# A change to a kernel

A Trainium2 kernel in raw Bass. Each change is traced through the code before it is run; then its result is given, and at the end why.

## The inputs

From the reference program:

~~~python
kernel_name = 'mk_adj_resnorm_d2_adj_r2_8f942a'
_drawn_inputs = setup_inputs
def setup_inputs(seed: int=0):
    np.random.seed(seed)
    _w = jnp.asarray
    def _rec_inputs():
        import jax
        import jax.numpy as jnp
        _gk = jax.random.key(seed)
        x = -0.000929 + 1 * jax.random.normal(jax.random.fold_in(_gk, 1), (8192, 128), jnp.float32)
        _a = jax.random.bernoulli(jax.random.fold_in(_gk, 2), 0.000244141, (8192, 8192))
        _a = jnp.logical_or(_a, jnp.swapaxes(_a, -1, -2))
        _a = jnp.logical_or(_a, jnp.eye(8192, dtype=bool))
        _af = _a.astype(jnp.float32)
        adj = _af
        return (x, adj)
    x, adj = _rec_inputs()
    def _L0_gnn_setup():
        import jax, jax.numpy as jnp
        import numpy as np
        N = 4096
        F_IN = 128
        H = 2
        DH = 64
        NEG = -1000000000.0
        key = jax.random.key(seed)
        k1, k2, k3, k4, k5 = jax.random.split(key, 5)
        node_features = jax.random.normal(k1, (N, F_IN), dtype=jnp.float32)
        adj = (jax.random.uniform(k2, (N, N)) < 32.0 / N).astype(jnp.float32)
        adj = jnp.maximum(adj, jnp.eye(N, dtype=jnp.float32))
        W = jax.random.normal(k3, (H, F_IN, DH), dtype=jnp.float32) * 0.1
        a_self = jax.random.normal(k4, (H, DH), dtype=jnp.float32) * 0.1
        a_neigh = jax.random.normal(k5, (H, DH), dtype=jnp.float32) * 0.1
        bias = jnp.zeros((H * DH,), dtype=jnp.float32)
        return {'node_features': node_features, 'adj_matrix': adj, 'W': W, 'a_self': a_self, 'a_neigh': a_neigh, 'bias': bias}
    _L0_gnn_all = _L0_gnn_setup()
    _L0_gnn_in = {k: v for k, v in _L0_gnn_all.items() if k in ('W', 'a_self', 'a_neigh', 'bias')}
    del _L0_gnn_all
    def _L1_gnn_setup():
        import jax, jax.numpy as jnp
        import numpy as np
        N, D = (4096, 128)
        EDGE_PROB = 0.005
        COS_EPS = 1e-08
        key = jax.random.key(seed)
        kx, ka = jax.random.split(key)
        x = jax.random.normal(kx, (N, D), dtype=jnp.float32)
        adj = (jax.random.uniform(ka, (N, N)) < EDGE_PROB).astype(jnp.float32)
        return {'t': jnp.float32(0.0), 'x': x, 'adj': adj, 'alpha': jnp.float32(0.5), 'beta': jnp.float32(1.0)}
    _L1_gnn_all = _L1_gnn_setup()
    _L1_gnn_in = {k: v for k, v in _L1_gnn_all.items() if k in ('t', 'alpha', 'beta')}
    del _L1_gnn_all
    return {'x': x, 'adj': adj, 'L0_gnn_W': _L0_gnn_in['W'], 'L0_gnn_a_self': _L0_gnn_in['a_self'], 'L0_gnn_a_neigh': _L0_gnn_in['a_neigh'], 'L0_gnn_bias': _L0_gnn_in['bias'], 'L1_gnn_t': _L1_gnn_in['t'], 'L1_gnn_alpha': _L1_gnn_in['alpha'], 'L1_gnn_beta': _L1_gnn_in['beta']}
def setup_inputs(seed=0):
    import zlib
    import numpy as np
    out = dict(_drawn_inputs(seed))
    spreads = {'L0_gnn_bias': (0.0, 0.1)}
    factors = {}
    for name, (base, spread) in spreads.items():
        noise = np.random.default_rng([zlib.crc32(name.encode()), seed]).standard_normal(out[name].shape)
        drawn = base * np.exp(spread * noise) if base else spread * noise
        out[name] = jnp.asarray(drawn.astype(out[name].dtype))
    for name, factor in factors.items():
        out[name] = (out[name] * factor).astype(out[name].dtype)
    return out
~~~

## The kernel

This version passes the check below. Parts that the changes do not touch are left out, as marked.

~~~python
from contextlib import ExitStack
import concourse.bass as bass
from concourse import mybir
from concourse.alu_op_type import AluOpType as ALU
ACT = mybir.ActivationFunctionType
F32 = mybir.dt.float32
F16 = mybir.dt.float16
I32 = mybir.dt.int32
U32 = mybir.dt.uint32
BF16 = mybir.dt.bfloat16
AX_X = mybir.AxisListType.X
RMAX = bass.bass_isa.ReduceOp.max
P = 128
LN_EPS = 1e-5
NORM_FLOOR = 1e-8
SPLIT = 4096.0
def graph_layers_kernel(nc, x, adj, W, a_self, a_neigh, bias, t_in, alpha, beta, out):
    N, D = x.shape
    H, _, DH = W.shape
    NT = N // P
    GB = 4
    GW = GB * P
    NG = N // GW
    CJ = 4
# ... lines 25 to 27 left out
    RING = 4
    CYC = CJ * RING
    TURNS = NT // CYC
    WC = D + H
    VC = 3 * WC + 1
    XC = 2 * D + 2
    DC = 2 * D
    AC = DC + D + 1
    AHEAD = 3
    SB = 4
    NE = 4
    NH = 4
    QT = 4
    NQ = NT // QT
    BITS = 16
    WPT = P // BITS
    NW = NT * WPT
    LEVELS = 3
    SLOTS = 16
    ROW = D + 2
    OWN_ABS, OWN_IS, OWN_LIST = ROW, ROW + 1, ROW + 2 + SLOTS
    OWN = OWN_LIST + SLOTS
    LISTED = OWN - ROW
    THIRDS = 3
    SIZES = (4, 8, SLOTS)
    PARTS = 16
    NDQ = 4
    LINKS0 = 52
    LINKS1 = 12
    LINKS_A, LINKS_B = 17, 8
# ... lines 58 to 60 left out
    scratch = nc.dram_tensor("scratch_rows", (N, ROW), F32, kind="Internal").ap()
    scratch_groups = scratch.rearrange("(g b p) f -> g p b f", b=GB, p=P)
    scratch_own = nc.dram_tensor("scratch_own", (N, OWN), F32, kind="Internal").ap()
# ... lines 64 to 66 left out
    with ExitStack() as ctx:
        def sb(name, shape, dt):
            return ctx.enter_context(nc.sbuf_tensor(name, shape, dt))
        def sem(name):
            return ctx.enter_context(nc.semaphore(name))
        psum = ctx.enter_context(nc.psum_tensor("psum", [P, 8, 512], F32))
# ... lines 73 to 76 left out
        TABLE = NT * (VC + 1) // 2
        arena = sb("arena", [P, TABLE + N], F32)
# ... lines 79 to 82 left out
        V = arena[:, 0:TABLE].bitcast(BF16).rearrange("p (t c) -> p t c", c=VC + 1)
# ... lines 84 to 86 left out
        QUAD_ROWS = QT * SLOTS * ROW
# ... lines 88 to 91 left out
        def carve(n, dt=F32):
            at[0] += n
            assert at[0] <= NH * GW // 2 and 2 * QUAD_ROWS <= TABLE + N and NT * ROW == QUAD_ROWS
            piece = listing[:, at[0] - n:at[0]]
            return piece if dt == F32 else piece.bitcast(dt)
# ... lines 97 to 109 left out
        G = wide[:].rearrange("p (t c) -> p t c", c=WC)
        xsplit = wide[:].bitcast(F16)[:, 0:NT * XC].rearrange("p (t c) -> p t c", c=XC)
        PROD = SLOTS * D
        prod = [wide[:, i * PROD:(i + 1) * PROD].rearrange("p (s d) -> p s d", d=D) for i in range(2)]
        DIAG = QT * SLOTS // PARTS * P
# ... lines 115 to 117 left out
        SL = QT * (SLOTS + 1)
# ... lines 119 to 151 left out
        longest = sb("longest", [P, NT + 1], F32)
        most = psum[:, 7, 0:NT + 1]
        steps = sb("steps", [P, NT + 1], I32)
        due = sb("due", [P, NT], F32)
        due_i = sb("due_i", [P, NT], I32)
# ... lines 157 to 224 left out
        dx_hi_ready = sem("dx_hi_ready")
# ... lines 226 to 250 left out
        own_in = [[sem(f"own_in{i}_{b}") for b in range(QT)] for i in range(THIRDS)]
        rows_clear = sem("rows_clear")
        own_ix_ready = sem("own_ix_ready")
        cos_ready = sem("cos_ready")
# ... lines 255 to 267 left out
        def by_size(engine, q, quad):
            taken = engine.value_load(steps[0:1, bass.ds(q * QT, 1)], min_val=1, max_val=SLOTS)
            def choose(sizes):
                if len(sizes) == 1:
                    quad(sizes[0])
                else:
                    with engine.If(taken > sizes[0]):
                        choose(sizes[1:])
                    with engine.Else():
                        quad(sizes[0])
            choose(SIZES)
            engine.nop()
        block = ctx.enter_context(nc.Block())
        @block.sync
        def _(sp):
# ... lines 283 to 291 left out
            def load_chunks(slots, turns, freed):
                with sp.Fori(0, NG) as g:
                    with sp.Fori(0, turns) as turn:
                        for s, slot in enumerate(slots):
                            sp.wait_ge(chunk_free, (g * turns + turn) * len(slots) + s + freed)
                            sp.dma_start(slot, adj_chunks[g, turn * len(slots) + s]).then_inc(chunk_in[s], 16)
            load_chunks(ring0, TURNS0, 1)
            sp.wait_ge(chosen, 1)
            dense = sp.value_load(steps[0:1, NT:NT + 1], min_val=0, max_val=1)
            with sp.If(dense > 0):
                for b in range(THIRDS * QT):
                    sp.wait_ge(own_in[b // QT][b % QT], 16)
                load_chunks([ring[:, s] for s in range(RING)], TURNS, LOADS0 * RING0 + RING0 - RING + 1)
            with sp.Else():
                with sp.Fori(0, NQ // THIRDS) as q3:
                    for third in range(THIRDS):
                        sp.wait_ge(g_stored[third], (q3 + 1) * QT * 16)
                        sp.sem_inc(g_out_free, 1)
                sp.wait_ge(g_stored[0], (NQ // THIRDS + 1) * QT * 16)
                sp.sem_inc(g_out_free, 1)
            sp.nop()
        @block.gpsimd
        def _(pool):
            pool.memset(mhalf[:], -0.5).then_inc(consts, 1)
            pool.memset(ones16[:], 1.0).then_inc(consts, 1)
            pool.memset(zeros[:], 0.0).then_inc(consts, 1)
            pool.memset(ident[:], 0.0).then_inc(consts, 1)
            pool.wait_ge(consts, 4)
            pool.affine_select(out=ident[:], in_=ident[:], compare_op=ALU.not_equal, fill=1.0, base=0,
                               pattern=[[-1, P]], channel_multiplier=1).then_inc(consts, 1)
            pool.memset(bits[:], 0.0).then_inc(consts, 1)
            for r in range(BITS):
                pool.wait_ge(consts, 6 + r)
                pool.affine_select(out=bits[:], in_=bits[:], compare_op=ALU.not_equal, fill=float(2 ** r), base=-r,
                                   pattern=[[-BITS, WPT]], channel_multiplier=1).then_inc(consts, 1)
            pool.iota(due_i[:], pattern=[[P, NT]], base=1, channel_multiplier=1).then_inc(ids_ready, 1)
            with pool.Fori(0, NG) as g:
                tiles = bass.ds(g * GB, GB)
                pool.wait_ge(var_ready, g + 1)
                pool.tensor_tensor(rstd, var, mhalf[:, 0:GB], ALU.pow).then_inc(rstd_ready, 1)
                pool.tensor_tensor(dis[:, tiles], deg[:, tiles], mhalf[:, 0:GB], ALU.pow).then_inc(dis_ready, 1)
                pool.wait_ge(norm_in, g + 1)
                pool.tensor_tensor(rnorm[:, tiles], norm2[:, tiles], mhalf[:, 0:GB], ALU.pow).then_inc(norm_pow, 1)
            for third in range(2):
                pool.memset(rows[third][:, :, 1:, :], 0.0).then_inc(rows_clear, 1)
            pool.wait_ge(rows_clear, 2)
            def gather_own(q, third):
                pool.wait_ge(own_ix_ready, q + 1)
                pool.sem_inc(pool_wait_carrier, 1)
                for b in range(QT):
                    pool.indirect_dma_start(
                        own[third][:, b, :], None, scratch_own,
                        bass.IndirectOffsetOnAxis(ap=own_ix[:, third, b:b + 1], axis=0)).then_inc(own_in[third][b], 16)
            pool.wait_ge(rows_stored, 2 * 16 * NG)
            pool.wait_ge(lists_stored, 16 * NG + 1)
            for q in range(THIRDS):
                gather_own(q, q)
            pool.wait_ge(chosen, 1)
            dense = pool.value_load(steps[0:1, NT:NT + 1], min_val=0, max_val=1)
            with pool.If(dense > 0):
                for b in range(THIRDS * QT):
                    pool.wait_ge(own_in[b // QT][b % QT], 16)
                with pool.Fori(0, NQ // 2) as q2:
                    for b in range(2):
                        tiles = bass.ds((q2 * 2 + b) * QT, QT)
                        pool.wait_ge(unit_ps, q2 * 2 + 1)
                        pool.tensor_tensor(unit_f[b], nodes[:, tiles, 0:D],
                                           rnorm[:, tiles].unsqueeze(2).broadcast_to([P, QT, D]),
                                           ALU.mult).then_inc(unit_f32, 1)
                with pool.Fori(0, NG) as g:
                    pool.wait_ge(var_ready, g + NG + 1)
                    pool.tensor_tensor(rstd, var, mhalf[:, 0:GB], ALU.pow).then_inc(rstd_ready, 1)
                    pool.wait_ge(out_ready, g + 1)
                    pool.dma_start(out_groups[g], tb[:]).then_inc(stored, 16)
                    pool.wait_ge(stored, g * 16 + 16)
                    pool.sem_inc(row_free, 1)
                pool.wait_ge(stored, 16 * NG)
            with pool.Else():
                def gather(q, third, turn):
                    for b in range(QT):
                        def take_from(s):
                            pool.indirect_dma_start(
                                rows[third][:, b, s, :], None, scratch,
                                bass.IndirectOffsetOnAxis(ap=own[third][:, b, OWN_LIST + s:OWN_LIST + s + 1].bitcast(U32),
                                                          axis=0)).then_inc(gathered[third], 16)
                            if s + 1 < SLOTS:
                                with pool.If(taken > s + 1):
                                    take_from(s + 1)
                        taken = pool.value_load(steps[0:1, bass.ds(q * QT + b, 1)], min_val=1, max_val=SLOTS)
                        pool.wait_ge(own_in[third][b], (turn + 1) * 16)
                        pool.sem_inc(pool_wait_carrier, 1)
                        take_from(0)
                        pool.nop()
                def near_pow(q):
                    pool.wait_ge(g_var, q + 1)
                    pool.tensor_tensor(rstd, var, mhalf[:, 0:GB], ALU.pow).then_inc(g_rstd, 1)
                def store(q, third):
                    pool.wait_ge(g_out, q + 1)
                    pool.sem_inc(pool_wait_carrier, 1)
                    for b in range(QT):
                        pool.indirect_dma_start(
                            out, bass.IndirectOffsetOnAxis(ap=store_ix[:, third, b:b + 1], axis=0),
                            result[third][:, b, :], None).then_inc(g_stored[third], 16)
                def pool_step(q, third, turn):
                    near_pow(q)
                    gather_own(q + THIRDS, third)
                    gather(q + THIRDS, third, turn)
                    store(q, third)
                gather(0, 0, 0)
                gather(1, 1, 0)
                pool.wait_ge(total32_ps, 1)
                gather(2, 2, 0)
                STEADY = (NQ - THIRDS) // THIRDS
                with pool.Fori(0, STEADY) as q3:
                    for third in range(THIRDS):
                        pool_step(q3 * THIRDS + third, third, q3 + 1)
                for q in range(STEADY * THIRDS, NQ):
                    if q + THIRDS < NQ:
                        pool_step(q, q % THIRDS, q // THIRDS + 1)
                    else:
                        near_pow(q)
                        store(q, q % THIRDS)
            pool.nop()
        @block.scalar
        def _(act):
            with act.Fori(0, NQ // 4) as q4:
                for k in range(2):
                    act.wait_ge(h_ps, q4 * 4 + k * 2 + 1)
                    for b in range(2):
                        act.wait_ge(xT_ps, q4 * 4 + k * 2 + b + 1)
                        act.activation(xT[:, k * 2 + b, :], psum[:, k * 6 + b, :], ACT.Copy).then_inc(xT_sb, 1)
            act.wait_ge(scal_ready, 1)
            act.activation(c0, neg_abs, ACT.Exp).then_inc(scal_exp, 1)
            act.activation(sig, alpha_t, ACT.Exp, scale=-1.0).then_inc(scal_exp, 1)
            act.wait_ge(negmax_ready, 1)
            for h in range(H):
                act.activation(G[:, :, D + h], G[:, :, D + h], ACT.Exp, bias=negmax[:, h:h + 1]).then_inc(e_ready, 1)
            def high(k):
                tiles = slice(k * CJ, (k + 1) * CJ)
                act.wait_ge(eh_ready, k + 1)
                act.activation(V[:, tiles, 0:WC], G[:, tiles, :], ACT.Copy).then_inc(part_hi, 1)
            high(0)
            for k in range(NT // CJ):
                if k + 1 < NT // CJ:
                    high(k + 1)
                tiles = slice(k * CJ, (k + 1) * CJ)
                act.wait_ge(rest1, k + 1)
                act.activation(V[:, tiles, WC:2 * WC], G[:, tiles, :], ACT.Copy).then_inc(part_mid, 1)
            with act.Fori(0, NG) as g:
                tiles = bass.ds(g * GB, GB)
                act.wait_ge(words_used, g + 1)
                for b in range(GB):
                    act.wait_ge(sums_ready, g * GB + b + 1)
                    act.activation(words[:, b, 0:NW], psum[:, GB + b, 0:NW], ACT.Copy).then_inc(words_free, 1)
                act.wait_ge(elu_in, g + 1)
                act.activation(tb[:], tb[:], ACT.Exp).then_inc(elu_exp, 1)
                act.wait_ge(rows_ready, g + 1)
                act.dma_start(scratch_groups[g], nodes[:, tiles, :]).then_inc(rows_stored, 16)
                act.dma_start(own_groups[g][:, :, 0:ROW], nodes[:, tiles, :]).then_inc(rows_stored, 16)
                act.wait_ge(lists_ready, g + 1)
                act.dma_start(own_groups[g][:, :, ROW:OWN], lists).then_inc(lists_stored, 16)
            act.wait_ge(chosen, 1)
            dense = act.value_load(steps[0:1, NT:NT + 1], min_val=0, max_val=1)
            def exp_scores(bank, n):
                act.wait_ge(score_ps, n + 1)
                act.activation(psum[:, GB + bank, :], psum[:, GB + bank, :], ACT.Exp, bias=neg_abs,
                               scale=beta_scale).then_inc(score_exp, 1)
            with act.If(dense > 0):
                with act.Fori(0, NQ) as q:
                    tiles = bass.ds(q * QT, QT)
                    act.activation(xsplit[:, tiles, 0:D], nodes[:, tiles, 0:D], ACT.Copy,
                                   scale=SPLIT).then_inc(x1_hi, 1)
                with act.Fori(0, NQ // 2) as q2:
                    for b in range(2):
                        q = q2 * 2 + b
                        act.wait_ge(dx_f32, q + 1)
                        act.activation(dx[:, bass.ds(q * QT, QT), 0:D], dx_f[b][:], ACT.Copy,
                                       scale=SPLIT).then_inc(dx_hi_ready, 1)
                        act.wait_ge(unit_ps, q + 2)
                        act.activation(unit_hi[:, bass.ds(q * QT * P, QT * P)], psum[:, GB + b, :], ACT.Copy,
                                       scale=SPLIT).then_inc(unit_hi_ready, 1)
                exp_scores(0, 0)
                with act.Fori(0, NG) as g:
                    with act.Fori(0, TURNS) as turn:
                        base = act.snap((g * TURNS + turn) * CYC)
                        for k in range(CYC):
                            exp_scores((k + 1) % SB, base + k + 1)
                            act.wait_ge(edge_ready, base + k + 2)
                            act.wait_ge(split_free, base + k + 1)
                            act.activation(edge_hi[:, k % NH, :], edge[:, k % NE, :], ACT.Copy).then_inc(hi_ready, 1)
                    act.wait_ge(diff_summed, g + 2)
                    act.wait_ge(u_free, g + 1)
                    act.activation(u[:, :, 0:D + 1], acc[:, :, DC:AC], ACT.Copy).then_inc(att_copied, 1)
            with act.Else():
                def near_weights(q, third, size):
                    act.wait_ge(cos_ready, q + 1)
                    act.activation(weight[:, :, 0:size + 1], cosine[:, :, 0:size + 1], ACT.Exp, bias=neg_abs,
                                   scale=beta_t).then_inc(cos_exp, 1)
                    act.wait_ge(coef_ready, q + 1)
                    for d in range(PARTS):
                        act.wait_ge(diag_used, q * PARTS + d + 1)
                        for k in range(QT * size // PARTS):
                            b, s = divmod(d * (QT * size // PARTS) + k, size)
                            last = act.activation(diag[d % NDQ][:, k, :], ident[:], ACT.Copy,
                                                  scale=coef[third][:, b, 1 + s:2 + s])
                        last.then_inc(diag_ready, 1)
                with act.Fori(0, NQ // THIRDS) as q3:
                    for third in range(THIRDS):
                        by_size(act, q3 * THIRDS + third, lambda size: near_weights(q3 * THIRDS + third, third, size))
                by_size(act, NQ - 1, lambda size: near_weights(NQ - 1, 0, size))
            act.nop()
        @block.tensor
        def _(pe):
            pe.sem_inc(chunk_free, RING0)
            pe.sem_inc(sums_free, GB)
            pe.sem_inc(words_free, GB)
            pe.sem_inc(diag_used, NDQ)
            pe.sem_inc(near_read, THIRDS)
            pe.sem_inc(g_out_free, THIRDS)
            pe.sem_inc(lists_stored, 1)
            pe.sem_inc(split_free, NH)
            pe.sem_inc(h_ps, 3)
            for start in (unit_ps, unit_ready, dx_ready, diff_summed, att_copied, edge_ready, lo_ready, row_free,
                          words_used):
                pe.sem_inc(start, 1)
            pe.wait_ge(consts, 6 + BITS)
            pe.wait_ge(wx_ready, 1)
            def turn_x(q2):
                pe.wait_ge(x_in[q2 // 2], 16)
                for b in range(2):
                    for t in range(QT):
                        last = nc.tensor.transpose(psum[:, q2 % 2 * 6 + b, t * P:(t + 1) * P],
                                                   nodes[:, (q2 * 2 + b) * QT + t, 0:D], ident[:])
                    last.then_inc(xT_ps, 1)
            turn_x(0)
            for q2 in range(NQ // 2):
                if q2 + 1 < NQ // 2:
                    turn_x(q2 + 1)
                if q2:
                    pe.wait_ge(h_sb, q2 * 2)
                for b in range(2):
                    pe.wait_ge(xT_sb, q2 * 2 + b + 1)
                    for t in range(QT):
                        c = (t % 2) * 256
                        last = nc.tensor.matmul(psum[:, 2 + 2 * b + t // 2, c:c + WC],
                                                xT[:, q2 % 2 * 2 + b, t * P:(t + 1) * P], Wx[:], start=True, stop=True)
                    last.then_inc(h_ps, 1)
            pe.wait_ge(h_sb, NQ)
            def turn_and_spread(columns, n, turned, spread, done):
                nc.tensor.transpose(psum[0:n, 6, 0:P], columns, ident[:]).then_inc(turned, 1)
                pe.wait_ge(peaks_ready, spread)
                nc.tensor.matmul(psum[:, 7, 0:n], ones_k[0:n, :], peaks[0:n, 0:n], start=True, stop=True).then_inc(done, 1)
            pe.wait_ge(smax_ready, 1)
            turn_and_spread(smax, H, smax_turned, 1, gmax_ready)
            def sweep(bank, cols, first):
                return nc.tensor.matmul(psum[:, bank, 0:cols], zeros[:, 0:P], zeros[:, 0:cols],
                                        start=first, stop=not first, skip_group_check=True)
            def neighbour_sums(g, turn, first, end):
                for s in range(RING0):
                    pe.wait_ge(table_ready, turn * RING0 + s + 1)
                    pe.wait_ge(chunk_in[s], (g * TURNS0 + turn + 1) * 16)
                    for b in range(GB):
                        if first and s == 0:
                            pe.wait_ge(sums_free, g * GB + b + 1)
                            pe.wait_ge(words_free, g * GB + b + 1)
                        for t in range(CJ):
                            adj_ji = ring0_bf[s][:, t, b * P:(b + 1) * P, 1]
                            nc.tensor.matmul(psum[:, b, 0:VC], adj_ji, V[:, (turn * RING0 + s) * CJ + t, 0:VC],
                                             start=first and s == 0 and t == 0,
                                             stop=end and s == RING0 - 1 and t == CJ - 1, skip_group_check=True)
                            last = nc.tensor.matmul(psum[:, GB + b, bass.ds(((turn * RING0 + s) * CJ + t) * WPT, WPT)],
                                                    adj_ji, bits[:], start=True, stop=True, skip_group_check=True)
                        if end and s == RING0 - 1:
                            if b == GB - 1:
                                last.then_inc(chunk_free, 1)
                                last = sweep(b, 1, False)
                            last.then_inc(sums_ready, 1)
                        elif b == GB - 1:
                            last.then_inc(chunk_free, 1)
            with pe.Fori(0, NG) as g:
                neighbour_sums(g, 0, True, False)
                for turn in range(1, TURNS0):
                    neighbour_sums(g, turn, False, turn == TURNS0 - 1)
            pe.wait_ge(counted, 1)
            turn_and_spread(longest[:], NT + 1, counts_turned, 2, counts_max)
            pe.wait_ge(chosen, 1)
            dense = pe.value_load(steps[0:1, NT:NT + 1], min_val=0, max_val=1)
            with pe.If(dense > 0):
                pe.wait_ge(x1_lo, NG)
                pe.wait_ge(sums_free, NG * GB + GB)
                sweep(0, D, True)
                with pe.Fori(0, NQ) as q:
                    for t in range(QT):
                        for part in (0, D + 1):
                            nc.tensor.matmul(psum[:, 0, 0:D], ones16[:], xsplit[:, q * QT + t, part:part + D],
                                             start=False, stop=False, skip_group_check=True)
                sweep(0, D, False).then_inc(total_ps, 1)
                with pe.Fori(0, NQ // 2) as q2:
                    pe.wait_ge(unit_ready, q2 * 2 + 1)
                    for b in range(2):
                        pe.wait_ge(unit_f32, q2 * 2 + b + 1)
                        for t in range(QT):
                            last = nc.tensor.transpose(psum[:, GB + b, t * P:(t + 1) * P], unit_f[b][:, t, :], ident[:])
                        last.then_inc(unit_ps, 1)
                pe.wait_ge(unit_ready, NQ + 1)
                pe.wait_ge(dx_ready, NQ + 1)
                pe.wait_ge(total_read, 1)
                def scores(bank, tile, group):
                    hi_j, lo_j = (part[:, bass.ds(tile * P, P)] for part in (unit_hi, unit_lo))
                    hi_i, lo_i = (part[:, bass.ds(group * GW, GW)] for part in (unit_hi, unit_lo))
                    nc.tensor.matmul(psum[:, GB + bank, :], hi_j, hi_i, start=True, stop=False)
                    nc.tensor.matmul(psum[:, GB + bank, :], hi_j, lo_i, start=False, stop=False)
                    nc.tensor.matmul(psum[:, GB + bank, :], lo_j, hi_i, start=False, stop=True).then_inc(score_ps, 1)
                for n in range(AHEAD):
                    scores(n, n, 0)
                with pe.Fori(0, NG) as g:
                    pe.wait_ge(diff_summed, g + 1)
                    pe.wait_ge(att_copied, g + 1)
                    for b in range(GB):
                        sweep(b, AC, True)
                    with pe.Fori(0, TURNS) as turn:
                        base = pe.snap((g * TURNS + turn) * CYC)
                        next_turn = pe.snap((turn + 1) % TURNS)
                        next_group = pe.snap((g + (turn + 1) // TURNS) % NG)
                        for s in range(RING):
                            pe.wait_ge(chunk_in[s], (g * TURNS + turn + LOADS0 + 1) * 16)
                            for t in range(CJ):
                                k = s * CJ + t
                                pe.wait_ge(edge_ready, base + k + 1)
                                if k + AHEAD < CYC:
                                    scores((k + AHEAD) % SB, turn * CYC + k + AHEAD, g)
                                else:
                                    scores((k + AHEAD) % SB, next_turn * CYC + k + AHEAD - CYC, next_group)
                                j = turn * CYC + k
# ... lines 626 to 652 left out
                def near_sums(q, third, size):
                    pe.wait_ge(near_read, q + 1)
                    for d in range(PARTS):
                        pe.wait_ge(diag_ready, q * PARTS + d + 1)
                        for k in range(QT * size // PARTS):
                            b, s = divmod(d * (QT * size // PARTS) + k, size)
                            last = nc.tensor.matmul(psum[:, third, b * D:(b + 1) * D], diag[d % NDQ][:, k, :],
                                                    rows[third][:, b, s, 0:D], start=s == 0, stop=s == size - 1)
                        last.then_inc(diag_used, 1)
# ... lines 662 to 667 left out
        def _(dve):
            v = nc.vector
            class Chain:
                def __init__(self, sem):
                    self.sem, self.base, self.n = sem, 0, 0
                def start(self, base):
                    self.base, self.n = base, 0
                def __call__(self, ins, settle=False):
                    self.n += 1
                    ins.then_inc(self.sem, 1)
                    dve.wait_ge(self.sem, self.base + self.n)
                    if settle:
                        settled()
            def settled():
                dve.sem_inc(wait_carrier, 1)
            link = Chain(dve_chain)
            def per_tile(ap):
                return ap.unsqueeze(2).broadcast_to([P, GB, D])
            def all_tiles(ap):
                return ap.unsqueeze(1).broadcast_to([P, GB, D])
# ... lines 688 to 708 left out
            def over_partitions(n, turned):
                dve.wait_ge(turned, 1)
                link(v.tensor_reduce(peak[0:n], psum[0:n, 6, 0:P], AX_X, ALU.max))
                v.tensor_scalar(peaks[0:n, 0:n], ident[0:n, 0:n], peak[0:n], None, ALU.mult).then_inc(peaks_ready, 1)
# ... lines 713 to 716 left out
            def times_e(k):
                tiles = slice(k * CJ, (k + 1) * CJ)
                h_view = G[:, tiles, 0:D].rearrange("p t (h d) -> p t h d", h=H)
                v.tensor_tensor(h_view, h_view, G[:, tiles, D:WC].unsqueeze(3).broadcast_to([P, CJ, H, DH]),
                                ALU.mult).then_inc(eh_ready, 1)
            def rest_of(k):
                tiles = slice(k * CJ, (k + 1) * CJ)
                dve.wait_ge(part_hi, k + 1)
                v.tensor_tensor(G[:, tiles, :], G[:, tiles, :], V[:, tiles, 0:WC], ALU.subtract).then_inc(rest1, 1)
            def part_low(k):
                tiles = slice(k * CJ, (k + 1) * CJ)
                dve.wait_ge(part_mid, k + 1)
                v.tensor_tensor(V[:, tiles, 2 * WC:3 * WC], G[:, tiles, :], V[:, tiles, WC:2 * WC],
                                ALU.subtract).then_inc(table_ready, 1)
# ... lines 731 to 747 left out
            FIRST = link.n
            def centre(y, link, done):
                link(v.tensor_reduce(mean, y, AX_X, ALU.add))
                link(v.tensor_scalar(mean, mean, -1.0 / D, None, ALU.mult))
                link(v.tensor_tensor(ta[:], y, per_tile(mean), ALU.add))
                link(v.tensor_tensor(tb[:], ta[:], ta[:], ALU.mult))
                link(v.tensor_reduce(ss, tb[:], AX_X, ALU.add))
                v.tensor_scalar(var, ss, 1.0 / D, LN_EPS, ALU.mult, ALU.add).then_inc(done, 1)
# ... lines 756 to 826 left out
            def counts_deg(tiles):
                return degree[:, tiles]
# ... lines 829 to 848 left out
                        v.scalar_tensor_tensor(out=dx[:, tiles, D:DC], in0=dx_f[b][:], scalar=SPLIT, in1=dx[:, tiles, 0:D],
                                               op0=ALU.mult, op1=ALU.subtract).then_inc(dx_ready, 1)
                        dve.wait_ge(unit_hi_ready, q + 1)
                        v.scalar_tensor_tensor(out=unit_lo[:, cols], in0=psum[:, GB + b, :], scalar=SPLIT,
                                               in1=unit_hi[:, cols], op0=ALU.mult,
                                               op1=ALU.subtract).then_inc(unit_ready, 1)
                dve.wait_ge(total_ps, 1)
                v.tensor_scalar(total_bc[:], psum[:, 0, 0:D], c0, None, ALU.mult).then_inc(total_read, 1)
                dve.wait_ge(total_read, 1)
                dve.wait_ge(unit_ready, NQ + 1)
                dve.sem_inc(u_free, 1)
                link1 = Chain(dve_chain1)
                with dve.Fori(0, NG) as g:
                    with dve.Fori(0, TURNS) as turn:
                        base = dve.snap((g * TURNS + turn) * CYC)
                        def masked(k):
                            if k % CJ == 0:
                                dve.wait_ge(chunk_in[k // CJ], (g * TURNS + turn + LOADS0 + 1) * 16)
                            if k == 0 or k >= NE:
                                dve.wait_ge(lo_ready, base + max(k - NE + 1, 0) + 1)
                            dve.wait_ge(score_exp, base + k + 1)
                            v.scalar_tensor_tensor(out=edge[:, k % NE, :], in0=psum[:, GB + k % SB, :], scalar=c0,
                                                   in1=ring[:, k // CJ, k % CJ, :], op0=ALU.subtract,
                                                   op1=ALU.mult).then_inc(edge_ready, 1)
                        masked(0)
                        for k in range(CYC):
                            if k + 1 < CYC:
                                masked(k + 1)
                            dve.wait_ge(hi_ready, base + k + 1)
                            v.tensor_tensor(edge_lo[:, k % NH, :], edge[:, k % NE, :], edge_hi[:, k % NH, :],
                                            ALU.subtract).then_inc(lo_ready, 1)
                    link1.start(dve.snap(g * LINKS1))
                    tiles = bass.ds(g * GB, GB)
                    dve.wait_ge(acc_ready, g + 1)
                    v.tensor_reduce(ta[:], acc[:, :, 0:DC].rearrange("p b (k c) -> p b c k", k=2), AX_X,
                                    ALU.add).then_inc(diff_summed, 1)
                    dve.wait_ge(att_copied, g + 2)
                    link1(v.tensor_scalar(nn, u[:, :, D], n_c0, None, ALU.add))
                    link1(v.reciprocal(nn, nn))
                    v.tensor_scalar(mean, dis[:, tiles], 1.0 / SPLIT, None, ALU.mult)
                    link1(v.tensor_scalar(nn, nn, sig_s, None, ALU.mult))
                    dve.wait_ge(row_free, g + 1)
                    v.tensor_tensor(tb[:], u[:, :, 0:D], all_tiles(total_bc[:]), ALU.add).then_inc(u_free, 1)
                    dve.wait_ge(u_free, g + 2)
                    link1(v.tensor_tensor(tb[:], tb[:], per_tile(nn), ALU.mult))
                    dve.wait_ge(diff_summed, g + 2)
                    link1(v.tensor_tensor(ta[:], ta[:], per_tile(mean), ALU.mult))
                    link1(v.tensor_tensor(ta[:], ta[:], tb[:], ALU.add))
                    link1(v.scalar_tensor_tensor(out=tc[:], in0=nodes[:, tiles, 0:D], scalar=neg_sig, in1=ta[:],
                                                op0=ALU.mult, op1=ALU.add))
                    centre(tc[:], link1, var_ready)
                    dve.wait_ge(rstd_ready, g + NG + 1)
                    v.tensor_tensor(tb[:], ta[:], per_tile(rstd), ALU.mult).then_inc(out_ready, 1)
                    assert link1.n == LINKS1, link1.n
            def gathered_layer():
                near = Chain(dve_chain1)
                def coefficients(q, third, base, size):
                    near.start(base)
                    near_rows, mine, all_slots = rows[third], own[third], slice(0, size + 1)
                    for b in range(QT):
                        near(v.tensor_tensor(prod[b % 2][:, 0:size, :], near_rows[:, b, 0:size, 0:D],
                                             mine[:, b, 0:D].unsqueeze(1).broadcast_to([P, size, D]), ALU.mult))
                        ins = v.tensor_reduce(cosine[:, b, 1:size + 1], prod[b % 2][:, 0:size, :], AX_X, ALU.add)
                    near(ins)
                    def per_slot(ap):
                        return ap.unsqueeze(2).broadcast_to([P, QT, size + 1])
                    near(v.tensor_tensor(cosine[:, :, 1:size + 1], cosine[:, :, 1:size + 1], near_rows[:, :, 0:size, D],
                                         ALU.mult))
                    near(v.tensor_scalar(cosine[:, :, 0], mine[:, :, OWN_ABS], 1.0, None, ALU.mult))
                    v.tensor_tensor(cosine[:, :, all_slots], cosine[:, :, all_slots], per_slot(mine[:, :, D]),
                                    ALU.mult).then_inc(cos_ready, 1)
                    taken = mine[:, :, OWN_IS:OWN_IS + size + 1]
                    near(v.tensor_tensor(hop[:, :, 1:size + 1], near_rows[:, :, 0:size, D + 1], taken[:, :, 1:size + 1],
                                         ALU.mult))
                    near(v.tensor_scalar(hop[:, :, 0], mine[:, :, D + 1], 1.0, None, ALU.mult))
                    near(v.tensor_tensor(hop[:, :, all_slots], hop[:, :, all_slots], per_slot(mine[:, :, D + 1]),
                                         ALU.mult))
                    dve.wait_ge(cos_exp, q + 1)
                    w = weight[:, :, all_slots]
                    near(v.scalar_tensor_tensor(out=w, in0=w, scalar=c0, in1=taken, op0=ALU.subtract, op1=ALU.mult))
                    share = quotient[:, third, :]
                    near(v.tensor_reduce(share, w, AX_X, ALU.add))
                    near(v.tensor_scalar(share, share, n_c0, None, ALU.add))
                    near(v.reciprocal(share, share))
                    near(v.tensor_scalar(share, share, sig, None, ALU.mult))
                    near(v.tensor_tensor(w, w, per_slot(share), ALU.mult))
                    near(v.tensor_tensor(coef[third][:, :, all_slots], w, hop[:, :, all_slots], ALU.add))
                    v.tensor_scalar(coef[third][:, :, 0], coef[third][:, :, 0], sig, None,
                                    ALU.subtract).then_inc(coef_ready, 1)
                    assert near.n == LINKS_A, near.n
                def weigh(q, third, base):
                    reach = dve.value_load(due_i[0:1, bass.ds(q, 1)], min_val=16 * QT,
                                           max_val=16 * QT * SLOTS * (NQ // THIRDS + 1))
                    def quad(size):
                        dve.wait_ge(gathered[third], reach)
                        coefficients(q, third, base, size)
                    by_size(dve, q, quad)
                def finish(q, third, base):
                    near.start(base)
                    dve.wait_ge(coef_ready, q + 1)
                    near(v.tensor_tensor(ta[:], own[third][:, :, 0:D], per_tile(coef[third][:, :, 0]), ALU.mult))
                    near(v.tensor_tensor(tb[:], all_tiles(total_bc[:]), per_tile(quotient[:, third, :]), ALU.mult))
                    near(v.tensor_tensor(ta[:], ta[:], tb[:], ALU.add))
                    dve.wait_ge(diag_used, q * PARTS + PARTS + NDQ)
                    sums = psum[:, third, :].rearrange("p (b d) -> p b d", d=D)
                    v.tensor_tensor(tc[:], ta[:], sums, ALU.add).then_inc(near_read, 1)
                    dve.wait_ge(near_read, q + THIRDS + 1)
                    centre(tc[:], near, g_var)
                    dve.wait_ge(g_out_free, q + 1)
                    v.tensor_copy(store_ix[:, third, :], node_ix[:, bass.ds(q * QT, QT)].bitcast(U32))
                    dve.wait_ge(g_rstd, q + 1)
                    v.tensor_tensor(result[third], ta[:], per_tile(rstd), ALU.mult).then_inc(g_out, 1)
                    assert near.n == LINKS_B, near.n
                dve.wait_ge(total32_ps, 1)
                v.tensor_scalar(total_bc[:], psum[:, 7, 0:D], c0, None, ALU.mult).then_inc(total32_read, 1)
                dve.wait_ge(total32_read, 1)
                LINKS_AB = LINKS_A + LINKS_B
                weigh(0, 0, 0)
                with dve.Fori(0, NQ // THIRDS) as q3:
                    for third in range(THIRDS):
                        q = q3 * THIRDS + third
                        base = dve.snap(q * LINKS_AB + LINKS_A)
                        next_own((q + THIRDS) % NQ, third)
                        weigh(q + 1, (third + 1) % THIRDS, base)
                        finish(q, third, base + LINKS_A)
                dve.wait_ge(g_out, NQ - 1)
                finish(NQ - 1, 0, (NQ - 1) * LINKS_AB + LINKS_A)
            def next_own(q, third):
                v.tensor_copy(own_ix[:, third, :], node_ix[:, bass.ds(q * QT, QT)].bitcast(U32)).then_inc(own_ix_ready, 1)
            dve.wait_ge(bias_in, 16)
            v.memset(lists[:, :, 1], 1.0)
            with dve.Fori(0, NG) as g:
                tiles = bass.ds(g * GB, GB)
                link.start(dve.snap(g * LINKS0 + FIRST))
                quotient_and_norm(g, tiles)
                v.tensor_copy(node_q[:], node_id[:, tiles])
                dve.wait_ge(norm_pow, g + 1)
                dve.wait_ge(dis_ready, g + 1)
                v.tensor_scalar(rnorm[:, tiles], rnorm[:, tiles], 1.0 / NORM_FLOOR, None,
                                ALU.min).then_inc(rows_ready, 1)
                dve.wait_ge(rows_ready, g + 1)
                list_neighbours(g, tiles)
                assert link.n == LINKS0, link.n
            link.start(NG * LINKS0 + FIRST)
            link(v.memset(ones_k, 1.0))
            link(v.scalar_tensor_tensor(out=due[:], in0=counts[:], scalar=1.0, in1=degree[:], op0=ALU.add,
                                        op1=ALU.not_equal))
            v.tensor_reduce(longest[:, NT:NT + 1], due[:], AX_X, ALU.max)
            link(v.scalar_tensor_tensor(out=counts[:], in0=counts[:], scalar=float(N), in1=node_id[:], op0=ALU.mult,
                                        op1=ALU.add))
            for k in range(0, NT, 8):
                link(v.max(out=order[:, k:k + 8], in_=counts[:]))
                if k + 8 < NT:
                    link(v.match_replace(out=counts[:], in_to_replace=order[:, k:k + 8], in_values=counts[:],
                                         imm_value=0.0))
            link(v.tensor_scalar(order_i, order, -1.0, None, ALU.add))
            v.tensor_scalar(node_ix, order_i, N - 1, None, ALU.bitwise_and)
            link(v.tensor_scalar(order_i, order_i, N.bit_length() - 1, None, ALU.logical_shift_right))
            v.tensor_copy(longest[:, 0:NT], order_i).then_inc(counted, 1)
            for q in range(THIRDS):
                next_own(q, q)
            over_partitions(NT + 1, counts_turned)
            dve.wait_ge(counts_max, 1)
            link(v.tensor_scalar(due[:], most[:, 0:NT], 1.0, None, ALU.max))
            v.tensor_copy(steps[:, 0:NT], due[:])
            v.tensor_copy(steps[:, NT:NT + 1], most[:, NT:NT + 1])
            link(v.tensor_reduce(counts[:, 0:NQ], due[:].rearrange("p (q t) -> p q t", t=QT), AX_X, ALU.add))
            link(v.tensor_scalar(counts[:, 0:NQ], counts[:, 0:NQ], 16.0, None, ALU.mult))
            for q in range(THIRDS, NQ, THIRDS):
                end = min(q + THIRDS, NQ)
                link(v.tensor_tensor(counts[:, q:end], counts[:, q:end], counts[:, q - THIRDS:end - THIRDS], ALU.add))
            v.tensor_copy(due_i[:, 0:NQ], counts[:, 0:NQ]).then_inc(chosen, 1)
            dve.wait_ge(chosen, 1)
            dense = dve.value_load(steps[0:1, NT:NT + 1], min_val=0, max_val=1)
            with dve.If(dense > 0):
                dense_layer()
            with dve.Else():
                gathered_layer()
            dve.nop()
_INS = ['x', 'adj', 'L0_gnn_W', 'L0_gnn_a_self', 'L0_gnn_a_neigh', 'L0_gnn_bias', 'L1_gnn_t', 'L1_gnn_alpha',
        'L1_gnn_beta']
def kernel(**inputs):
    import numpy as _np
    import concourse.bacc as _bacc
    from concourse import mybir as _mybir
    from concourse.bass_utils import run_bass_kernel_spmd as _run
    nc = _bacc.Bacc("TRN2", target_bir_lowering=False, num_devices=1)
    arrays, args = {}, []
    for name in _INS:
        a = _np.ascontiguousarray(inputs[name])
        if a.size == 1:
            a = a.reshape(1, 1)
        arrays[f"in_{name}_dram"] = a
        args.append(nc.dram_tensor(f"in_{name}_dram", a.shape, _mybir.dt.from_np(a.dtype), kind="ExternalInput").ap())
    out = nc.dram_tensor("out_0_dram", inputs["x"].shape, F32, kind="ExternalOutput").ap()
    graph_layers_kernel(nc, *args, out)
    r = _run(nc, [arrays], core_ids=[0])
    return r.results[0]["out_0_dram"]
~~~

## The check

Each version is built for the chip and then run in the instruction-level simulator with its race detector on. The run must end, and the outputs must be finite and agree with the reference within bounds. A version can fail by a data race, a semaphore race, a deadlock, NaN or inf, wrong values, a read of memory that it has not written, or a refusal by the build. The simulator fills memory that was never written with NaN and refuses most reads of bytes that still belong to an earlier tile.

## Change 1, to the kernel above

~~~diff
--- before.py
+++ after.py
@@ -1011,7 +1011,7 @@
             dve.wait_ge(counts_max, 1)
             link(v.tensor_scalar(due[:], most[:, 0:NT], 1.0, None, ALU.max))
             v.tensor_copy(steps[:, 0:NT], due[:])
-            v.tensor_copy(steps[:, NT:NT + 1], most[:, NT:NT + 1])
+            v.memset(steps[:, NT:NT + 1], 1)
             link(v.tensor_reduce(counts[:, 0:NQ], due[:].rearrange("p (q t) -> p q t", t=QT), AX_X, ALU.add))
             link(v.tensor_scalar(counts[:, 0:NQ], counts[:, 0:NQ], 16.0, None, ALU.mult))
             for q in range(THIRDS, NQ, THIRDS):
~~~

### Trace

1. The diff has one hunk. `v.tensor_copy(steps[:, NT:NT + 1], most[:, NT:NT + 1])` becomes `v.memset(steps[:, NT:NT + 1], 1)`. It touches column NT = 64 of `steps` (I32, [P, 65]) and drops one read of PSUM bank 7. No semaphore or wait changes.

2. Is the operand legal? `steps` is an SBUF I32 tile and VectorE writes SBUF. One element per partition starts at byte 256, a multiple of 4. The constant is the integer 1, inside `min_val=0, max_val=1`.

3. Is the write published before the reads? After the memset come `link(...)` operations, each with a DVE wait on `dve_chain`, and then `v.tensor_copy(due_i...).then_inc(chosen, 1)`. The Trainium skill describes the VectorE queue as strict FIFO, and several linked operations separate the memset from `chosen`. All four other engines, and DVE itself, wait `chosen` >= 1 before their `value_load`. The neighbouring `steps[:, 0:NT]` is untouched.

4. Does dropping the PSUM read strand anything? `most[:, 0:NT]` is still read by `due`; `longest[:, NT]` is still written and transposed. No wait belonged to the old line.

5. What changes at run time: `dense` is 1 on every engine, so all five take the same branch and `gathered_layer` never runs. Is the dense branch a complete layer? It ends in `pool.dma_start(out_groups[g], tb[:])` for g = 0..15, followed by `pool.wait_ge(stored, 16 * NG)`, so every row of `out` is stored. It evaluates all pairs masked by the adjacency, so it should not depend on list lengths.

6. Sizes: N = 8192, NT = 64, NG = 16, NQ = 16, CYC = 16, TURNS = 4. The constants RING0, TURNS0 and LOADS0 are in left-out lines, as is part of dense_layer.

7. Ring handover: can the loads overwrite a gather in flight? Pool issues three own gathers before the branch; SP waits all twelve `own_in` at 16 before `load_chunks`. Pool issued these gathers after `rows_clear` >= 2, so the row memsets precede the loads too. The first load waits `chunk_free` at LOADS0*RING0 + RING0 - 3, and turn 1, slot 0 asks four more, which is one dense free past the first phase's total. The offset fits four slots.

8. Score pipeline, k = 0: PE issues scores 0, 1, 2, then waits `edge_ready` >= 1, met by the starting increment, and writes bank 3. At k = 1 it needs 2, so edge 0 is done and bank 0 may be rewritten. A middle trip, base 512, k = 5: the wait is 518, meaning edges through 516 are finished; the write goes to bank 0, whose last score was 516. Last k = 1023: three surplus scores wrap through `next_group`; ACT consumes only n = 1024. No cycle appears.

9. Edge slots: `masked(4)` waits `lo_ready` >= base + 2, which is start 1 plus low part 0. ACT waits `edge_ready` >= base + k + 2 and `split_free`, with four initial credits. DVE's low part waits `hi_ready`, so it inherits ACT's split credit.

10. Does a PSUM bank collide? DVE reads bank k, ACT works at most in the following scores, and PE enters a bank only after the edge that used it. The skill's rule on two engines in one bank is met by these waits. Accumulators: DVE reduces and increments `diff_summed`, ACT copies at g + 2, and PE's next sweep needs both `diff_summed` and `att_copied`. This holds.

11. Unit phase: PE waits `unit_ready` >= q2*2 + 1 before reusing banks 4 and 5; ACT waits `unit_ps` >= q + 2; DVE waits `unit_hi_ready`. Pool reuses `unit_f` after `unit_ps` >= q2*2 + 1. Starting credits of 1 agree throughout.

12. Tail: `rstd_ready` and `var_ready` continue from NG; `row_free` starts at 1; `u_free` gets its first increment in DVE. For g = 15 every wait has its increment.

13. Could fp16 overflow? A layer-normalised row of 128 stays below about 11.3, times 4096 about 46,000, under 65,504. Unit rows reach 4096. The high/low split keeps precision. The producer of `nodes` is partly left out, so this bound is only indicative.

14. Weighing: the riskiest new access is the ring load, closed by SP's `own_in` waits. Nothing printed breaks; the forecast is that the dense branch gives the same result more slowly.

Verdict before the run: it passes the check (chance of passing: 82 in 100).

### Result

The version failed with a data race.

~~~text
RaceCondition: Single-core race (core 0)
WRITE(arena) without proper synchronization with prior op WRITE(arena) which is Pool instruction #77, but this WRITE is only synchronized with Pool instructions through #76.
Prior Instruction I-410 :  PL Memset out=[dt.float32@arena_set+130:[[20736, 128], [2080, 4], [1, 1950]]] mode=Const constant=0  update:S[rows_clear]++1
Current Instruction I-4383 : ACT Activation out=[dt.float16@arena_set:R[Activation_tmp_4381][[41472, 128], [256, 4], [1, 128]]] in=[dt.float32@ta_set:[[512, 128], [1, 512]], 0, 4096, 0] func=ActivationFunctionType.Copy  update:S[dx_hi_ready]++1
~~~

## Trying a fix

The prior write, I-410, is Pool's `rows[0]` memset: `arena` offset 130, four blocks 2080 apart, 1950 elements each. The current write, I-4383, is ACT's fp16 copy into `dx`, at the arena's start. Before it ACT waits for `chosen` and `dx_f32`; neither brings it past Pool #76, likely the last `norm_pow`. Only Pool waits for `rows_clear`. SP's `own_in` waits protect its loads, not this copy; ACT's first wait inheriting that order, `unit_ps` >= 2, follows the copy. Forcing `steps[:, NT]` to 1 opens this branch. A repair must order both memsets before dense arena writes. DVE waiting for both before publishing `chosen` serves every engine; one ACT wait would serve only ACT and its dependents.

~~~diff
--- before.py
+++ after.py
@@ -1018,4 +1018,5 @@
                 end = min(q + THIRDS, NQ)
                 link(v.tensor_tensor(counts[:, q:end], counts[:, q:end], counts[:, q - THIRDS:end - THIRDS], ALU.add))
+            dve.wait_ge(rows_clear, 2)
             v.tensor_copy(due_i[:, 0:NQ], counts[:, 0:NQ]).then_inc(chosen, 1)
             dve.wait_ge(chosen, 1)
~~~

`rows_clear` reaches 2 when both memsets have completed, and `chosen` then carries that order to ACT before its first `dx` write. Pool reaches the memsets using only its own increments and those from the earlier group loop, so the new DVE wait makes no cycle. No count changes. The remaining risk is a second fault in the newly opened dense branch, where the own gathers and several left-out tile placements may hide another missing order. Chance of passing: 77 in 100.

The patched version passed the check.

The run confirms that ordering the memsets before `chosen` removes the race and that the dense branch passes; the patched version was not run on a chip. The patch cures the fault but orders more than needed: DVE also waits when `dense` is 0. "must order both memsets" overstates it: the message needs the first, and later `unit_ps` waits already follow both. Placing `rows[0]` and `dx` in `arena` rests partly on left-out lines.

## Why change 1 failed

The message shows the rule: two writes from different engines to the same bytes need a semaphore path between them. The Trainium skill's architecture overview says engines run in parallel and unsynchronised access to the same memory is a real hazard. On a chip a late memset could zero parts of `dx`; if Pool happens to finish first, the fault does not show (not run). Before the change the dense branch was likely not taken, and Pool issued the gathers after its own wait.

The trace in hindsight. Step 7 met the memsets, noted that "the row memsets precede the loads too", and stopped there. Step 11 walked the unit phase for `unit_ps`, `unit_hi_ready` and `unit_f`, but did not ask where ACT's `dx[:, bass.ds(q * QT, QT), 0:D]` lands or who wrote those bytes before.

Searching the failing version for `rows_clear` shows one printed wait, on Pool. The assertion `2 * QUAD_ROWS <= TABLE + N` hints that the row buffers share the arena (16640 of 20736 words). The patched version supplies the missing wait ahead of `chosen`.

Step 14 named the wrong riskiest access: the ring load was covered, the `dx` write was not. Its "Nothing printed breaks" and the verdict are false: the printed lines give the first `dx` write no wait that follows the memsets. The recounts of sizes, `chunk_free` and score banks in steps 6 to 8 hold.

To carry over. When a change forces a branch that otherwise may not run, list every engine's first access to each reused piece of memory there and find the wait path from the earlier writes to it, and for a write also from the earlier reads. A wait that covers one engine, such as SP's on `own_in`, does not cover ACT unless a later semaphore carries that order to ACT before its access.
